# A change to a kernel

A Trainium2 kernel in raw Bass. Each change is traced through the code before it is run; then its result is given, and at the end why.

## The inputs

From the reference program:

~~~python
kernel_name = 'mk_gnn_ffn_d2_gnn_r32_cc86c4'
~~~

The reference program's inputs, by name, type and shape:

~~~text
x: float32 [256, 512]
src: int32 [4352]
dst: int32 [4352]
edge_attr_512: float32 [4352, 512]
L0_gnn_W: float32 [512, 512]
L0_gnn_b: float32 [512]
L0_gnn_diffusion_weights: float32 [4]
L0_ffn_Wr: float32 [512, 4]
L0_ffn_br: float32 [4]
L0_ffn_Wgate: float32 [4, 512, 4]
L0_ffn_bgate: float32 [4, 4]
L0_ffn_W1: float32 [16, 512, 64]
L0_ffn_W3: float32 [16, 512, 64]
L0_ffn_W2: float32 [16, 64, 512]
L1_gnn_path_coeffs: float32 [64]
L1_gnn_path_indices: int32 [64, 3]
L1_ffn_controller: float32 [512, 16, 4]
L1_ffn_f1: float32 [512, 16, 4, 32]
L1_ffn_f2: float32 [16, 4, 32, 512]
~~~

## The kernel

This version passes the check below. Parts that the changes do not touch are left out, as marked.

~~~python
import concourse.bass as bass
from concourse import mybir
from contextlib import ExitStack
def graph_and_experts(nc, x, src, dst, edge, gnn_w, gnn_b, diff_w, wr, br, wgate, bgate,
                      w1, w3, w2, coef, paths, ctrl, f1, f2, out):
    F32, BF16, I32 = mybir.dt.float32, mybir.dt.bfloat16, mybir.dt.int32
    ALU, ACT, AX = mybir.AluOpType, mybir.ActivationFunctionType, mybir.AxisListType
    P = 128
    N, D = x.shape
    H = N // P
    KC = D // P
    E = src.shape[0]
    T = E // P
    NP = coef.shape[0]
    U = 32
    NS = D // U
    G = wr.shape[1]
    EX = wgate.shape[1]
    HC = w2.shape[0] // P
    STEPS = diff_w.shape[0] - 1
    TG = 16
    NG = N // TG
    ES = ctrl.shape[1]
    FC = f2.shape[0] // P
    EQ = ES // FC
    FE = P // EQ
    PH = P // TG
    ROWQ = 4
    RQ = P // ROWQ
    EQX = EX // ROWQ
    QF = FC // EQ
    GR = 32 // TG
    NR = P // 32
    BLOCKS = [10, 14, 10]
    FIRST = [0, 10, 24]
    KEPT = [8, 6, 4]
    PT = 4
    PE_TILES = BLOCKS[0]
    PT2 = [k - PT for k in KEPT]
    ROW_PATHS = -(-NP // 3)
    COL_PATHS = -(-NP // 6)
    assert NS ** 6 <= 2 ** 24
    LEAD, REST_LEAD = 6, 11
    NB = len(BLOCKS)
    QT = -(-PE_TILES // 4)
    BMAX = max(BLOCKS)
    LATE = FIRST[2]
    SLOTS = 12
    OWN_SLOTS, XN_SLOTS, PART_SLOTS = 5, 2, 3
    DR = 5
    BEHIND = 14
    DIRECT = [16, 16, 0]
    SPLIT = 5
    OH_A, OH_B = 5, 9
    assert sum(BLOCKS) == T and STEPS == 3
    with ExitStack() as ctx:
        def sb(name, shape, dt=F32):
            return ctx.enter_context(nc.sbuf_tensor(name, shape, dt))
        def sem(name):
            return ctx.enter_context(nc.semaphore(name))
        psum = ctx.enter_context(nc.psum_tensor("psum", [P, 8 * 512], F32))
        bank = [psum[:, i * 512:(i + 1) * 512] for i in range(8)]
        def path_sums(k):
            return psum[:, 4 * 512:].rearrange("p (s e) -> p s e", e=PT * U)[:, bass.ds(k, 1), :].rearrange("p o e -> p (o e)")
        def more_sums(b, k):
            n = PT2[b] * U
            return psum[:, 0:NS * n].rearrange("p (s e) -> p s e", e=n)[:, bass.ds(k, 1), :].rearrange("p o e -> p (o e)")
        xs = sb("xs", [P, H, D])
        xn = sb("xn", [P, H, D])
        edges = sb("edges", [P, T, D])
        src_t = sb("src_t", [P, H, PE_TILES * P], BF16)
        xn_rows = nc.dram_tensor("xn_rows", [N, D], F32, kind="Internal").ap()
        big = sb("big", [P, (2 * BLOCKS[0] + BLOCKS[1] + BLOCKS[1] - KEPT[1]) * D + T * N // 2 + 2 * T + 3 * NP])
        prod = sb("prod", [P, OWN_SLOTS, BMAX, U])
        dst_oh = sb("dst_oh", [P, DR, N])
        xparts = sb("xparts", [P, 3, H, D], BF16)
        ident = sb("ident", [P, P])
        iota_b = sb("iota_b", [P, N], BF16)
        node_id = sb("node_id", [P, H])
        zero_b = sb("zero_b", [P, P], BF16)
        coef_b = sb("coef_b", [P, NP])
        path_w = sb("path_w", [1, ROW_PATHS + 2 * COL_PATHS], I32)
        idx_f = sb("idx_f", [P, 2, T])
        stats = sb("stats", [P, H, 6])
        mv = sb("mv", [P, H, 2])
        rstd = sb("rstd", [P, H])
        root = sb("root", [P, H + 1])
        eps = sb("eps", [P, 1])
        small = prod[:].rearrange("p s t u -> p (s t u)")
        def extra_slots(room, n):
            return room[:, 0:n * BMAX * U].rearrange("p (s t u) -> p s t u", s=n, u=U)
        slots = [prod[:, i] for i in range(OWN_SLOTS)]
        for room, n in ((xn[:].rearrange("p h d -> p (h d)"), XN_SLOTS),
                        (xparts[:].rearrange("p k h d -> p (k h d)").bitcast(F32), PART_SLOTS),
                        (src_t[:].rearrange("p h n -> p (h n)").bitcast(F32), SLOTS - OWN_SLOTS - XN_SLOTS - PART_SLOTS)):
            slots += [extra_slots(room, n)[:, i] for i in range(n)]
        def slot(n):
            return slots[n % SLOTS]
        def direct(b, p):
            return p < DIRECT[b]
        def carve(base, dt_size=4):
            at = [0]
            flat = base
            def take(shape, dt=F32):
                n = 1
                for s in shape:
                    n *= s
                words = n if dt != BF16 else (n + 1) // 2
                v = flat[:, at[0]:at[0] + words]
                at[0] += words
                assert at[0] <= flat.shape[1], (at[0], flat.shape)
                if dt != F32:
                    v = v.bitcast(dt)
                names = "abcd"[:len(shape)]
                if len(shape) > 1:
                    v = v.rearrange(f"p ({' '.join(names)}) -> p {' '.join(names)}",
                                    **{c: s for c, s in zip(names, shape)})
                return v
            return take
        take = carve(big[:, :])
        w_sb = take([KC, D])
        w1_sb = take([KC, w1.shape[1]])
        w3_sb = take([KC, w3.shape[1]])
        w2_sb = take([HC, D])
        src_oh = take([T, N], BF16)
        take = carve(big[:, :])
        x1g = [take([BLOCKS[0], D]), take([BLOCKS[1], D])]
        late_sums = take([BLOCKS[1] - KEPT[1], D])
        sum_room = [take([BLOCKS[0], D]), late_sums]
        dst_ohb = take([T, N], BF16)
        idx_i = take([2, T], I32)
        path_i = take([NP, 3], I32)[0:1]
        kept_sums = [sum_room[0][:, 0:KEPT[0], :], x1g[1][:, 0:KEPT[1], :], sum_room[0][:, 0:KEPT[2], :]]
        rest_sums = [sum_room[0][:, KEPT[0]:, :], sum_room[1], sum_room[0][:, KEPT[2]:, :]]
        take = carve(x1g[1][:, KEPT[1]:, :].rearrange("p t f -> p (t f)"))
        sum_parts = take([SPLIT, 3, D], BF16)
        late = edges[:, LATE:T, :].rearrange("p t f -> p (t f)")
        take = carve(late)
        xnT = take([KC, N])
        bias_b = take([D])
        eye = take([H, N])
        adj = take([H, N])
        cur = take([H, D])
        cmat = take([H, N])
        link_b = take([H, N], BF16)
        rsum = take([H, 1])
        rinv = take([H, 1])
        w0sum = take([H, 1])
        series, series2 = (xparts[:, k].rearrange("p h d -> p (h d)").bitcast(F32).rearrange("p (h n) -> p h n", h=H)
                           for k in range(2))
        src_bc = carve(small)([PE_TILES * P], BF16)
        rest = carve(small)([H, D])
        take = carve(late)
        take([KC, N])
        hT = take([HC, N])
        gate = [take([N]), take([N])]
        twT = take([N])
        spread = take([HC * P])[:, 0:EQX * (HC * P // EX)].rearrange("p (e n) -> p e n", e=EQX)
        src_b = take([T], BF16)
        ident_b = take([P], BF16)
        dw_b = take([STEPS + 1])
        route_bias = take([G + EX])
        tw_sb = take([H * EX])
        w_cat = take([KC, G + EX])
        take = carve(edges[:, 0:LATE, :].rearrange("p t f -> p (t f)"))
        f1_sb = take([KC, f1.shape[1]])
        f2_lo = take([6, D])
        ctrl_sb = take([KC, ES])
        f2_hi = carve(late)([FC - 6, D])
        take = carve(big[:, :])
        set_of, row_sets, row_group = take([EQ]), take([P // EQ]), take([PH])
        group_of, pair_of = take([PH]), take([GR])
# ... lines 173 to 185 left out
        def load_words(engine, lo, n):
            regs = [engine.alloc_register(f"{engine.engine.name}_word{load_words.made + i}") for i in range(n)]
            load_words.made += n
            engine.load(regs, path_w[0:1, lo:lo + n])
            return [engine.snap(r, donate=True, min_val=0, max_val=NS ** 6 - 1) for r in regs]
        load_words.made = 0
        def moved(engine, value, top):
            reg = engine.alloc_register(f"{engine.engine.name}_moved{load_words.made}")
            load_words.made += 1
            engine.reg_mov(reg, value)
            return engine.snap(reg, donate=True, min_val=0, max_val=top)
        def move_word(engine, words, i):
            words[i] = moved(engine, words[i], NS ** 6 - 1)
        def column(word, field):
            v = word
            if field:
                v = v // NS ** field
            if field < 5:
                v = v % NS
            return nc.s_assert_within(v, 0, NS - 1,
                                      skip_runtime_bounds_check_because="segment numbers are below the segments")
        def segment(ap, seg):
            return ap.rearrange("p t (s u) -> p t s u", u=U)[:, :, bass.ds(seg, 1), :].rearrange("p t o u -> p t (o u)")
        def first_column(words, p):
            return column(words[p % ROW_PATHS], 2 * (p // ROW_PATHS))
        def out_column(words, p):
            return column(words[p % ROW_PATHS], 2 * (p // ROW_PATHS) + 1)
        def single_column(words, p):
            return column(words[p // 6], p % 6)
        def scatter_order(b):
            tiles = [FIRST[b] + i % BLOCKS[b] for i in range(KEPT[b], KEPT[b] + BLOCKS[b])]
            return [(FIRST[b] + i, t) for i, t in enumerate(tiles)]
        def tile_sums(b, t):
            i = t - FIRST[b]
            return kept_sums[b][:, i, :] if i < KEPT[b] else rest_sums[b][:, i - KEPT[b], :]
        def scatter_paths(b):
            n = BLOCKS[b - 1] if b else 0
            return [1 + i * (NP - 4) // n for i in range(n)]
        scatter_tile = {n: t for b in range(NB) for n, t in scatter_order(b)}
        split_tiles = [t for _, t in scatter_order(NB - 1)][BLOCKS[NB - 1] - SPLIT:]
        def gather_bank(t):
            return bank[(0, 1, 2, 4, 5, 6, 7, 3)[t % 8]]
        def copied_before(t):
            return (t + 1) // 2
        def sum_banks(b):
            return [4, 5, 6, 7] + list(range(PT2[b]))
        def banks_before(b):
            return sum(len(sum_banks(i)) for i in range(b))
        def rows_bank(q, h):
            return bank[(6, 7, 0, 1, 2, 3, 4, 5)[H * q + h]]
        def f2_sb(c):
            return f2_lo[:, c, :] if c < 6 else f2_hi[:, c - 6, :]
# ... lines 238 to 244 left out
        chain = sem("chain")
        var_ready, root_ready = sem("var_ready"), sem("root_ready")
        xn_ready, xnT_ps, xnT_ready = sem("xn_ready"), sem("xnT_ps"), sem("xnT_ready")
# ... lines 248 to 262 left out
        block_ps, block_out = sem("block_ps"), sem("block_out")
        scattered, x3_ready = sem("scattered"), sem("x3_ready")
        half_done = sem("half_done")
# ... lines 266 to 276 left out
        def halves(ap):
            return ap.rearrange("(h p) f -> p h f", p=P)
        def rows(ap):
            return ap.rearrange("(c p) n -> p c n", p=P)
        edge_v = edge.rearrange("(p t) f -> p t f", p=P)
        @block.sync
        def _(sp):
            sp.dma_start(idx_i[:, 0], src.rearrange("(p t) -> p t", p=P)).then_inc(idx_in, 16)
            sp.dma_start(idx_i[:, 1], dst.rearrange("(p t) -> p t", p=P)).then_inc(idx_in, 16)
            sp.dma_start(xs[:], halves(x)).then_inc(x_in, 16)
            sp.dma_start(w_sb, rows(gnn_w)).then_inc(w_in, 16)
            sp.dma_start(bias_b, gnn_b.rearrange("(o n) -> o n", o=1).broadcast_to([P, D])).then_inc(bias_in, 16)
# ... lines 289 to 298 left out
            for b in range(NB - 1):
                t = FIRST[b]
                sp.dma_start(edges[:, t:t + BLOCKS[b], :], edge_v[:, t:t + BLOCKS[b], :]).then_inc(edge_in[b], 16)
            for h in range(H):
                sp.wait_ge(xn_ready, 2 * H + h + 1)
                sp.dma_start(xn_rows[h * P:(h + 1) * P, :], xn[:, h, :]).then_inc(xn_out, 16)
            for i, t in enumerate(range(LATE, T, 2)):
                sp.wait_ge(mults, 20 + 8 * i)
# ... lines 307 to 319 left out
            for h in range(H):
                sp.wait_ge(fin, h + 1)
                sp.dma_start(halves(out)[:, h, :], xs[:, h, :]).then_inc(stored, 16)
            sp.wait_ge(stored, 16 * H)
        @block.gpsimd
        def _(pool):
            def eye_of(ap, base, made_at):
                pool.wait_ge(made, made_at)
                return nc.gpsimd.affine_select(out=ap, in_=ap, compare_op=ALU.not_equal, fill=1.0, base=base,
                                               pattern=[[-1, ap.shape[-1]]], channel_multiplier=1)
            nc.gpsimd.memset(ident[:], 0.0).then_inc(made, 1)
            nc.gpsimd.memset(ident_b, 0.0).then_inc(made, 1)
            nc.gpsimd.memset(eye, 0.0).then_inc(made, 1)
            nc.gpsimd.memset(zero_b[:], 0.0).then_inc(const, 1)
            nc.gpsimd.iota(iota_b[:], pattern=[[1, N]], base=0, channel_multiplier=0,
                           allow_small_or_imprecise_dtypes=True).then_inc(const, 1)
            nc.gpsimd.iota(node_id[:], pattern=[[P, H]], base=0, channel_multiplier=1,
                           allow_small_or_imprecise_dtypes=True).then_inc(const, 1)
            nc.gpsimd.memset(eps[:], 1e-5).then_inc(const, 1)
            eye_of(ident[:], 0, 1).then_inc(const, 1)
            eye_of(ident_b, 0, 2).then_inc(const, 1)
            for h in range(H):
                eye_of(eye[:, h, :], P * h, 3).then_inc(const, 1)
            pool.wait_ge(xn_ready, 2 * H)
            nc.gpsimd.memset(spread, 0.0).then_inc(made, 1)
            for j in range(ROWQ):
# ... lines 346 to 349 left out
            def gather_rows(b):
                if b == 1:
                    pool.wait_ge(xn_out, 16 * H)
                else:
                    pool.wait_ge(mults, NP * (b - 1))
                for i in range(BLOCKS[b]):
                    nc.gpsimd.indirect_dma_start(
                        out=x1g[b % 2][:, i, :], out_offset=None, in_=xn_rows,
                        in_offset=bass.IndirectOffsetOnAxis(ap=idx_i[:, 0, FIRST[b] + i:FIRST[b] + i + 1], axis=0))\
                        .then_inc(row_in[b], 16)
# ... lines 360 to 366 left out
            nc.gpsimd.iota(tie.rearrange("p (g t) -> p g t", t=TG), pattern=[[0, PH], [1, TG]], base=0,
                           channel_multiplier=0, allow_small_or_imprecise_dtypes=True).then_inc(sel_ready, 1)
            se_v = select.rearrange("k (c g e) -> k c g e", g=PH, e=EQ)
            for h in range(H):
# ... lines 371 to 375 left out
        def _(act):
            def root_of_variance(n, h):
                act.wait_ge(var_ready, H * n + h + 1)
                nc.scalar.activation(root[:, h:h + 1], mv[:, h, 1:2], ACT.Sqrt, bias=eps[:]).then_inc(root_ready, 1)
            def copy_xnT(stage, to):
                act.wait_ge(xnT_ps, 2 * stage + 1)
                nc.scalar.activation(to[:, 0:2, :].rearrange("p c n -> p (c n)"), bank[0], ACT.Copy)\
                    .then_inc(xnT_ready, 1)
            act.wait_ge(const, 4)
            def copy_broadcast(lo, hi):
                for q in range(lo, hi):
                    n = min(4, PE_TILES - 4 * q) * P
                    act.wait_ge(bc_ps, q + 1)
                    nc.scalar.activation(src_bc[:, q * 512:q * 512 + n], bank[6 + q % 2][:, 0:n], ACT.Copy)\
                        .then_inc(bc_copied, 1)
# ... lines 391 to 395 left out
            act.wait_ge(xnT_ps, 2)
            nc.scalar.activation(xnT[:, 2:4, :].rearrange("p c n -> p (c n)"), bank[1], ACT.Copy).then_inc(xnT_ready, 1)
            act.wait_ge(xnT_ready, 2)
            for h in range(H):
                act.wait_ge(diff_ps, h + 1)
                nc.scalar.activation(xn[:, h, :], bank[6 + h], ACT.Relu, scale=rinv[:, h, :]).then_inc(relu_done, 1)
            for h in range(H):
                root_of_variance(1, h)
# ... lines 404 to 412 left out
            for h in range(H):
                root_of_variance(2, h)
                act.wait_ge(xn_ready, 2 * H + h + 1)
                nc.scalar.activation(xparts[:, 0, h, :], xn[:, h, :], ACT.Copy).then_inc(part_a, 1)
                act.wait_ge(part_r, 2 * h + 1)
                nc.scalar.activation(xparts[:, 1, h, :], rest[:, h, :], ACT.Copy).then_inc(part_a, 1)
            def copy_gathered(t):
                act.wait_ge(gat_ps, t + 1)
                nc.scalar.activation(x1g[0][:, t, :], gather_bank(t), ACT.Copy).then_inc(gathered, 1)
            def one_hot(n):
                if n >= DR:
                    act.wait_ge(scattered, n - DR + 1)
                nc.scalar.activation(dst_oh[:, n % DR, :], dst_ohb[:, scatter_tile[n], :], ACT.Copy).then_inc(dst_made, 1)
            def scattered_at(n):
                b = max(i for i in range(NB) if FIRST[i] <= n)
                return NP * (b + 1) + scatter_paths(b + 1)[n - FIRST[b]]
            words = []
            def scale(n):
# ... lines 431 to 434 left out
                if p == DIRECT[b]:
                    act.wait_ge(edge_in[b], 16 if b < NB - 1 else 16 * (BLOCKS[b] // 2))
                if b and (p % 6 == 0 or p == DIRECT[b]):
                    move_word(act, words, p // 6)
                act.wait_ge(psums, n + 1 - SLOTS)
                act.wait_ge(sums, n + 1 - SLOTS)
                nc.scalar.activation(slot(n)[:, 0:BLOCKS[b], :],
                                     segment(edges[:, FIRST[b]:FIRST[b] + BLOCKS[b], :], single_column(words, p)),
                                     ACT.Copy, scale=coef_b[:, p:p + 1]).then_inc(scaled, 1)
            def copy_sums(b, lo, hi):
                if b >= 2:
                    act.wait_ge(scattered, FIRST[b - 1])
                for i, q in enumerate(sum_banks(b)[lo:hi], lo):
                    act.wait_ge(block_ps, banks_before(b) + i + 1)
                    if i < PT:
                        nc.scalar.activation(
                            kept_sums[b][:, 0:PT, i * P:(i + 1) * P].rearrange("p t (k u) -> p k t u", u=U),
                            bank[q].rearrange("p (k t u) -> p k t u", t=PT, u=U), ACT.Copy).then_inc(block_out, 1)
                    else:
                        w = D // PT2[b]
                        nc.scalar.activation(
                            kept_sums[b][:, PT:KEPT[b], (i - PT) * w:(i - PT + 1) * w].rearrange("p t (k u) -> p k t u", u=U),
                            bank[q].rearrange("p (k t u) -> p k t u", t=PT2[b], u=U), ACT.Copy).then_inc(block_out, 1)
            act.wait_ge(small_in, 16 * 5)
            act.wait_ge(onehot, 2 * T)
            for n in range(DR):
                one_hot(n)
            for t in range(0, BLOCKS[0], 2):
                copy_gathered(t)
            for n in range(NP * NB):
                b, p = n // NP, n % NP
                if b == 1 and p == 0:
                    copy_sums(0, 0, 8)
                if b == 2 and p == 0:
                    act.wait_ge(scattered, FIRST[1])
                    for i in range(BLOCKS[b] - KEPT[b]):
                        nc.scalar.activation(rest_sums[b][:, i, :], zero_b[:, 0:1].broadcast_to([P, D]), ACT.Copy)\
                            .then_inc(cleared[b], 1)
                for m in range(DR, T - SPLIT):
                    if scattered_at(m - DR) + BEHIND == n:
                        one_hot(m)
                if not direct(b, p):
                    scale(n)
                if b == 2 and p == LEAD - 1:
                    copy_sums(1, 0, PT)
                if b == 2 and p == REST_LEAD - 1:
                    copy_sums(1, PT, 8)
            for m in range(DR, T - SPLIT):
                if scattered_at(m - DR) + BEHIND >= NP * NB:
                    one_hot(m)
            copy_sums(NB - 1, 0, 8)
            act.wait_ge(sums, NP * NB)
            act.wait_ge(block_out, banks_before(NB))
            for i in range(SPLIT + 1):
                if i < SPLIT:
                    nc.scalar.activation(sum_parts[:, i, 0, :], tile_sums(NB - 1, split_tiles[i]), ACT.Copy).then_inc(hi_done, 1)
                if i:
                    act.wait_ge(left_done, i)
                    nc.scalar.activation(sum_parts[:, i - 1, 1, :], tile_sums(NB - 1, split_tiles[i - 1]), ACT.Copy)\
                        .then_inc(mid_done, 1)
            for h in range(H):
                root_of_variance(3, h)
            copy_xnT(2, xnT2)
            for i in range(0, H * NR, 2):
                act.wait_ge(y_ps, i + 1)
                nc.scalar.activation(yT[:, :, :, 8 * i:8 * i + 8].rearrange("p k c n -> p (k c) n"),
                                     bank[i].rearrange("p (a n) -> p a n", n=GR * EQ), ACT.Copy).then_inc(y_even, 1)
            for k in range(2):
                act.wait_ge(hidT_ps, k + 1)
                nc.scalar.activation(hid_bd[:, 8 * k:8 * k + 8, :].rearrange("p c n -> p (c n)"), bank[4 + k], ACT.Copy)\
                    .then_inc(bd_made, 1)
            for q in range(QF):
                act.wait_ge(rows_ps, H * q + 1)
                nc.scalar.activation(made_rows[:, q, 0, :], rows_bank(q, 0), ACT.Copy).then_inc(rows_h0, 1)
        @block.vector
        def _(dve):
            links = [0]
            lns = [0]
            def link(ins):
                links[0] += 1
                ins.then_inc(chain, 1)
                dve.wait_ge(chain, links[0])
            def variance(h):
                link(nc.vector.bn_stats(out=stats[:, h, :], in_=xs[:, h, :]))
                nc.vector.bn_aggr(out=mv[:, h, :], in_=stats[:, h, :]).then_inc(var_ready, 1)
            def normalise(h):
                lns[0] += 1
                dve.wait_ge(root_ready, lns[0])
                link(nc.vector.reciprocal(rstd[:, h:h + 1], root[:, h:h + 1]))
                nc.vector.tensor_scalar(xn[:, h, :], xs[:, h, :], mv[:, h, 0:1], rstd[:, h:h + 1],
                                        ALU.subtract, ALU.mult).then_inc(xn_ready, 1)
            def copy_xnT(stage, to):
                dve.wait_ge(xnT_ps, 2 * stage + 2)
                nc.vector.tensor_copy(to[:, 2:4, :].rearrange("p c n -> p (c n)"), bank[1]).then_inc(xnT_ready, 1)
            def one_hots(lo, hi):
                for t in range(lo, hi):
                    nc.vector.tensor_scalar(src_oh[:, t, :], iota_b[:], idx_f[:, 0, t:t + 1], None, ALU.is_equal)\
                        .then_inc(onehot, 1)
                    nc.vector.tensor_scalar(dst_ohb[:, t, :], iota_b[:], idx_f[:, 1, t:t + 1], None, ALU.is_equal)\
                        .then_inc(onehot, 1)
            dve.wait_ge(idx_in, 32)
            nc.vector.tensor_copy(idx_f[:], idx_i).then_inc(idx_ready, 1)
            nc.vector.tensor_copy(src_b, idx_i[:, 0]).then_inc(idx_ready, 1)
            dve.wait_ge(idx_ready, 2)
            dve.wait_ge(const, 3)
            one_hots(0, OH_A)
            dve.wait_ge(x_in, 16)
            for h in range(H):
                variance(h)
            one_hots(OH_A, OH_B)
            for h in range(H):
                normalise(h)
            one_hots(OH_B, T)
            dve.wait_ge(onehot, 2 * T)
            for h in range(H):
                dve.wait_ge(cnt_ps, 1)
                nc.vector.tensor_scalar(link_b[:, h, :], bank[4 + h][:, 0:N], 0.5, None, ALU.is_gt).then_inc(link_ready, 1)
            def src_one_hots(lo, hi):
                for q in range(lo, hi):
                    n = min(4, PE_TILES - 4 * q) * P
                    dve.wait_ge(bc_copied, q + 1)
                    for h in range(H):
                        nc.vector.tensor_scalar(src_t[:, h, q * 512:q * 512 + n], src_bc[:, q * 512:q * 512 + n],
                                                node_id[:, h:h + 1], None, ALU.is_equal).then_inc(src_made, 1)
# ... lines 559 to 561 left out
            for h in range(H):
                last = nc.vector.scalar_tensor_tensor(out=adj[:, h, :], in0=bank[0][:, h * N:(h + 1) * N], scalar=0.5,
                                                      in1=eye[:, h, :], op0=ALU.is_gt, op1=ALU.add,
                                                      accum_out=rsum[:, h, :])
                last.then_inc(adj_ready, 1)
# ... lines 567 to 572 left out
            dve.wait_ge(h_ps, 1)
            nc.vector.tensor_tensor(cur[:, 0, :], bank[2], bias_b, ALU.add).then_inc(h_ready, 1)
            src_one_hots(1, 2)
            dve.wait_ge(s2_ps, 1)
            for h in range(H):
                nc.vector.scalar_tensor_tensor(out=series2[:, h, :], in0=bank[1][:, h * N:(h + 1) * N], scalar=dw_b[:, 3:4],
                                               in1=series2[:, h, :], op0=ALU.mult, op1=ALU.add).then_inc(series2_ready, 1)
            nc.vector.tensor_scalar(series, adj, dw_b[:, 1:2], None, ALU.mult).then_inc(chain, 1)
            nc.vector.tensor_scalar(w0sum, rsum, dw_b[:, 0:1], None, ALU.mult).then_inc(chain, 1)
# ... lines 582 to 586 left out
            dve.wait_ge(h_ps, 2)
            nc.vector.tensor_tensor(cur[:, 1, :], bank[3], bias_b, ALU.add).then_inc(h_ready, 1)
            src_one_hots(2, 3)
            dve.wait_ge(s3_ps, 1)
# ... lines 591 to 601 left out
            R = H * (1 + G)
            sm = [0]
            def room(n):
                v = small[:, sm[0]:sm[0] + n]
                sm[0] += n
                return v
# ... lines 608 to 620 left out
            def pairs():
                return room(R * G * G).rearrange("p (r i j) -> p r i j", i=G, j=G)
# ... lines 623 to 659 left out
                def part(lo, n):
                    return path_w[:, lo:lo + n].rearrange("o (n k) -> o n k", k=1)
# ... lines 662 to 679 left out
            def hidden(c):
                dve.wait_ge(gated, c + 1)
                nc.vector.tensor_tensor(hT[:, c, :], gate[c % 2], bank[2 + c % 4][:, N:2 * N], ALU.mult).then_inc(hid, 1)
# ... lines 683 to 695 left out
            for h in range(H):
                dve.wait_ge(down_ps, h + 1)
                nc.vector.tensor_tensor(xs[:, h, :], xs[:, h, :], bank[2 + h], ALU.add).then_inc(x2_ready, 1)
                dve.wait_ge(x2_ready, h + 1)
                variance(h)
                normalise(h)
                for k in range(2):
                    dve.wait_ge(part_a, 2 * h + k + 1)
                    dve.wait_ge(xn_ready, 2 * H + h + 1)
                    if k:
                        dve.wait_ge(part_r, 2 * h + 1)
# ... lines 707 to 711 left out
            for t in range(1, BLOCKS[0], 2):
                dve.wait_ge(gat_ps, t + 1)
                nc.vector.tensor_copy(x1g[0][:, t, :], gather_bank(t)).then_inc(gathered_odd, 1)
            dve.wait_ge(gathered_odd, BLOCKS[0] // 2)
            words += [[None] * len(words[0]) for _ in range(1, NB)]
            def multiply(n):
# ... lines 718 to 732 left out
                if direct(b, p):
# ... lines 734 to 736 left out
                    nc.vector.scalar_tensor_tensor(
                        out=v, in0=segment(xg[:, 0:tiles, :], first_column(words[b], p)), scalar=coef_b[:, p:p + 1],
                        in1=segment(edges[:, FIRST[b]:FIRST[b] + tiles, :], i2), op0=ALU.mult, op1=ALU.mult).then_inc(mults, 1)
                    return
                dve.wait_ge(scaled, sum(not direct(*divmod(m, NP)) for m in range(n + 1)))
                nc.vector.tensor_tensor(v, segment(xg[:, 0:tiles, :], first_column(words[b], p)), v, ALU.mult).then_inc(mults, 1)
            def add(n):
                b, p = divmod(n, NP)
                if p == 0:
                    dve.wait_ge(mults, n + 1)
                    dve.wait_ge(cleared[b], 1 if b < NB - 1 else BLOCKS[b] - KEPT[b])
                if n:
                    dve.wait_ge(sums, n)
                v = segment(rest_sums[b], out_column(words[b], p))
                nc.vector.tensor_tensor(v, v, slot(n)[:, KEPT[b]:BLOCKS[b], :], ALU.add).then_inc(sums, 1)
            multiply(0)
            for n in range(NP * NB):
                if n + 1 < NP * NB:
                    multiply(n + 1)
                add(n)
            for i in range(SPLIT + 1):
                if i < SPLIT:
                    v = tile_sums(NB - 1, split_tiles[i])
                    dve.wait_ge(hi_done, i + 1)
                    nc.vector.tensor_tensor(v, v, sum_parts[:, i, 0, :], ALU.subtract).then_inc(left_done, 1)
                if i:
                    dve.wait_ge(mid_done, i)
                    nc.vector.tensor_tensor(sum_parts[:, i - 1, 2, :], tile_sums(NB - 1, split_tiles[i - 1]),
                                            sum_parts[:, i - 1, 1, :], ALU.subtract).then_inc(lo_done, 1)
            dve.wait_ge(mults, NP * NB)
            def fold(to, of, k):
                return nc.vector.tensor_reduce(to.rearrange("p (e o) -> p e o", o=1), of.rearrange("p (a e) -> p e a", e=k), AX.X,
                                               ALU.add)
            def count_runs(to, of, k):
                return nc.vector.tensor_reduce(to.rearrange("p (e o) -> p e o", o=1), of.rearrange("p (e a) -> p e a", e=k), AX.X,
                                               ALU.add)
            link(fold(set_of, ident[:], EQ))
            link(count_runs(row_sets, ident[:], P // EQ))
            link(fold(row_group, row_sets, PH))
            link(count_runs(group_of, ident[:], PH))
            fold(pair_of, group_of, GR).then_inc(row_masks, 1)
            nc.vector.tensor_copy(set_wide.rearrange("p (e f) -> p e f", f=FE),
                                  set_of.rearrange("p (e o) -> p e o", o=1).broadcast_to([P, EQ, FE])).then_inc(row_masks, 1)
            nc.vector.tensor_copy(group_wide.rearrange("p (g t) -> p g t", t=TG),
                                  row_group.rearrange("p (g o) -> p g o", o=1).broadcast_to([P, PH, TG])).then_inc(row_masks, 1)
            for h in range(H):
                dve.wait_ge(half_done, h + 1)
                nc.vector.tensor_tensor(xs[:, h, :], xs[:, h, :], bank[2 + h], ALU.add).then_inc(x3_ready, 1)
                if h:
                    normalise(h - 1)
                dve.wait_ge(x3_ready, h + 1)
                variance(h)
            normalise(H - 1)
            copy_xnT(2, xnT2)
            dve.wait_ge(sel_ready, 3)
            dve.wait_ge(lg_ps, 1)
            link(nc.vector.scalar_tensor_tensor(out=logit, in0=tie, scalar=1e-6 / (TG - 1), in1=bank[4][:, 0:P],
                                                op0=ALU.mult, op1=ALU.add))
            lg = logit.rearrange("p (g t) -> p g t", t=TG)
            tp = top.rearrange("p (g o) -> p g o", o=1)
            link(nc.vector.tensor_reduce(tp, lg, AX.X, ALU.max))
            nc.vector.tensor_tensor(permT.rearrange("p (g t) -> p g t", t=TG), lg, tp.broadcast_to([P, PH, TG]), ALU.is_equal)\
                .then_inc(perm_ready, 1)
            dve.wait_ge(perm_ready, 1)
            nc.vector.tensor_copy(permT_b, permT).then_inc(perm_ready, 1)
            dve.wait_ge(row_masks, 3)
            dve.wait_ge(pt_ps, 1)
            for k in range(GR):
                nc.vector.tensor_scalar(perm_r[:, :, :, k, :].rearrange("p h c e -> p (h c) e"),
                                        bank[5][:, 0:P].rearrange("p (c e) -> p c e", e=EQ), pair_of[:, k:k + 1], None, ALU.mult)\
                    .then_inc(bd_ready, 1)
            for i in range(1, H * NR, 2):
                dve.wait_ge(y_ps, i + 1)
                nc.vector.tensor_copy(yT[:, :, :, 8 * i:8 * i + 8].rearrange("p k c n -> p (k c) n"),
                                      bank[i].rearrange("p (a n) -> p a n", n=GR * EQ)).then_inc(y_odd, 1)
            for h in range(H):
                dve.wait_ge(pf_ps, h + 1)
                nc.vector.tensor_tensor(
                    back[:, h], bank[h].rearrange("p (a n) -> p a n", n=P),
                    group_wide.rearrange("p (a n) -> p a n", a=1).broadcast_to([P, QF, P]), ALU.mult).then_inc(back_ready, 1)
# ... lines 817 to 825 left out
            for h in range(H):
                dve.wait_ge(res_ps, h + 1)
                nc.vector.tensor_tensor(xs[:, h, :], xs[:, h, :], bank[6 + h], ALU.add).then_inc(fin, 1)
        @block.tensor
        def _(pe):
            mm = nc.tensor.matmul
            def keep_warm(to, n):
                for _ in range(n):
                    mm(to[:, 0:N], zero_b[:], iota_b[:], start=True, stop=True)
            def transpose_xn(stage):
                for h in range(H):
                    if stage:
                        keep_warm(bank[5], ((34, 6), (18, 12))[stage - 1][h])
                    pe.wait_ge(xn_ready, H * (stage if stage < 2 else 3) + h + 1)
                    for kc in range(KC):
                        last = nc.tensor.transpose(bank[kc // 2][:, (kc % 2) * N + h * P:(kc % 2) * N + (h + 1) * P],
# ... lines 842 to 849 left out
            def broadcast(q):
                if q >= 2:
                    pe.wait_ge(bc_copied, q - 1)
                for t in range(4 * q, min(4 * q + 4, PE_TILES)):
                    last = mm(bank[6 + q % 2][:, (t % 4) * P:(t % 4 + 1) * P], src_b[:, t:t + 1].broadcast_to([P, P]),
                              ident_b, start=True, stop=True)
                last.then_inc(bc_ps, 1)
            def count(lo, hi):
                for t in range(lo, hi):
                    pe.wait_ge(onehot, 2 * (t + 1))
                    for h in range(H):
                        last = mm(bank[4 + h][:, 0:N], src_oh[:, t, h * P:(h + 1) * P], dst_ohb[:, t, :],
                                  start=t == 0, stop=t == T - 1)
                if hi == T:
                    last.then_inc(cnt_ps, 1)
# ... lines 865 to 871 left out
            def project(h, lo, hi):
                for kc in range(lo, hi):
                    last = mm(bank[2 + h], xnT[:, kc, h * P:(h + 1) * P], w_sb[:, kc, :], start=kc == 0, stop=kc == KC - 1)
                if hi == KC:
                    last.then_inc(h_ps, 1)
            def square(to, left, right, done, ready):
                for h in range(H):
                    for c in range(H):
                        pe.wait_ge(ready, c + 1)
                        last = mm(to[:, h * N:(h + 1) * N], left[:, c, h * P:(h + 1) * P], right[:, c, :],
                                  start=c == 0, stop=c == H - 1)
                last.then_inc(done, 1)
# ... lines 884 to 913 left out
            for c in range(HC):
                if c >= 4:
                    pe.wait_ge(hid, c - 3)
                for n, w in enumerate((w1_sb, w3_sb)):
                    for kc in range(KC):
                        last = mm(bank[2 + c % 4][:, n * N:(n + 1) * N], w[:, kc, c * P:(c + 1) * P], xnT[:, kc, :],
                                  start=kc == 0, stop=kc == KC - 1)
                last.then_inc(up_ps, 1)
                if c == 4:
                    pe.wait_ge(tw_ready, H)
                    for h in range(H):
                        last = nc.tensor.transpose(bank[7][0:EX, h * P:(h + 1) * P], tw_sb[:, h * EX:(h + 1) * EX], ident[:])
                    last.then_inc(twT_ps, 1)
                if c == 5:
                    pe.wait_ge(twT_ready, ROWQ)
                    pe.wait_ge(sel_ready, 1)
                    for i in range(HC // ROWQ):
                        for j in range(ROWQ):
                            last = mm(bank[(0, 1, 6, 7)[j]][:, i * N:(i + 1) * N],
                                      spread[j * RQ:j * RQ + EX, 2 * i:2 * i + 2, :].rearrange("k e n -> k (e n)"),
                                      twT[j * RQ:j * RQ + EX, :], start=True, stop=True)
                            if i == HC // ROWQ - 1:
                                last.then_inc(tw_ps, 1)
            pe.wait_ge(w2_in, 16)
            for h in range(H):
                for c in range(HC):
                    if h == 0 and c % 2 == 0:
                        pe.wait_ge(hid_w, c // 2 + 1)
                    last = mm(bank[2 + h], hT[:, c, h * P:(h + 1) * P], w2_sb[:, c, :], start=c == 0, stop=c == HC - 1)
                last.then_inc(down_ps, 1)
            def gather_part(t, h, k):
                last = mm(gather_bank(t), src_t[:, h, t * P:(t + 1) * P], xparts[:, k, h, :],
                          start=h == 0 and k == 0, stop=h == H - 1 and k == 2)
                if h == H - 1 and k == 2:
                    last.then_inc(gat_ps, 1)
            def gather(t):
                if t % 2 == 0:
                    pe.wait_ge(gathered, copied_before(t - 7))
                else:
                    pe.wait_ge(gathered_odd, (t - 7) // 2)
                for h in range(H):
                    for k in range(3):
                        gather_part(t, h, k)
            def scatter(b, n, t):
                if n == FIRST[b]:
                    pe.wait_ge(sums, NP * (b + 1))
                if t == FIRST[b] or n == 0:
                    pe.wait_ge(block_out, banks_before(b + 1))
                pe.wait_ge(dst_made, n + 1)
                for h in range(H):
                    last = mm(bank[2 + h], dst_oh[:, n % DR, h * P:(h + 1) * P], tile_sums(b, t), start=n == 0, stop=False)
                last.then_inc(scattered, 1)
            def scatter_split(i):
                pe.wait_ge(lo_done, i + 1)
                for h in range(H):
                    for k in range(3):
                        last = mm(bank[2 + h], dst_ohb[:, split_tiles[i], h * P:(h + 1) * P], sum_parts[:, i, k, :],
                                  start=False, stop=i == SPLIT - 1 and k == 2)
                    if i == SPLIT - 1:
                        last.then_inc(half_done, 1)
            pe.wait_ge(src_made, 2 * QT)
            pe.wait_ge(part_a, 2)
            pe.wait_ge(part_r, 2)
            pe.wait_ge(x2_ready, 1)
            for t in range(8):
                if t == 7:
                    pe.wait_ge(x2_ready, H)
                for k in range(3):
                    gather_part(t, 0, k)
            for k in range(3):
                pe.wait_ge((part_a, part_a, part_r)[k], (3, 4, 4)[k])
                for t in range(8):
                    gather_part(t, 1, k)
            for t in range(8, BLOCKS[0]):
                gather(t)
            pe.wait_ge(packed, 3)
            words = load_words(pe, ROW_PATHS + COL_PATHS, COL_PATHS)
            for b in range(NB):
                scatters = scatter_order(b - 1) if b else []
                scatter_at = scatter_paths(b)
                if b == 0:
                    pe.wait_ge(gathered, copied_before(BLOCKS[0]))
                    pe.wait_ge(gathered_odd, BLOCKS[0] // 2)
                for i, q in enumerate(sum_banks(b)):
                    if b:
                        pe.wait_ge(block_out, banks_before(b - 1) + i + 1)
                    mm(bank[q], zero_b[:], dst_ohb[:, 0:2, :].rearrange("p t n -> p (t n)"), start=True, stop=False)
                    for _ in range(2 if b else 0):
                        mm(bank[4][:, 0:N], zero_b[:], iota_b[:], start=False, stop=False, skip_group_check=True)
                for p in range(NP):
                    if b and p % 6 == 0:
# ... lines 1005 to 1007 left out
                    product = slot(NP * b + p)
                    last = mm(path_sums(to), ident[:], product[:, 0:PT].rearrange("p t u -> p (t u)"),
                              start=False, stop=False, skip_group_check=True)
                    if KEPT[b] > PT:
                        last = mm(more_sums(b, to), ident[:], product[:, PT:KEPT[b]].rearrange("p t u -> p (t u)"),
                                  start=False, stop=False, skip_group_check=True)
                    last.then_inc(psums, 1)
                    if KEPT[b] > PT and b and p % 2:
                        mm(bank[4][:, 0:N], zero_b[:], iota_b[:], start=False, stop=False, skip_group_check=True)
                    if p in scatter_at:
                        scatter(b - 1, *scatters[scatter_at.index(p)])
                for q in sum_banks(b):
                    mm(bank[q], zero_b[:], dst_ohb[:, 0:2, :].rearrange("p t n -> p (t n)"), start=False, stop=True).then_inc(block_ps, 1)
            pe.wait_ge(sums, NP * NB)
            for n, t in scatter_order(NB - 1)[:BLOCKS[NB - 1] - SPLIT]:
                scatter(NB - 1, n, t)
            for i in range(SPLIT):
                scatter_split(i)
            transpose_xn(2)
            pe.wait_ge(ctrl_in, 16)
            for kc in range(KC):
                for h in range(H):
                    last = mm(bank[4][h * ES:(h + 1) * ES, 0:P], ctrl_sb[:, kc, :], xnT2[:, kc, h * P:(h + 1) * P],
                              start=kc == 0, stop=kc == KC - 1)
            last.then_inc(lg_ps, 1)
            keep_warm(bank[7], 14)
            pe.wait_ge(perm_ready, 1)
            nc.tensor.transpose(bank[5][:, 0:P], permT, ident[:]).then_inc(pt_ps, 1)
            keep_warm(bank[7], 5)
            pe.wait_ge(bd_ready, GR)
            for h in range(H):
                for kc in range(KC):
                    for r in range(NR):
                        last = mm(bank[NR * h + r][:, kc * P:(kc + 1) * P], xn[32 * r:32 * r + 32, h, kc * P:(kc + 1) * P],
                                  perm_r[32 * r:32 * r + 32, h].rearrange("p c g e -> p (c g e)"), start=True, stop=True)
                        if kc == KC - 1:
                            last.then_inc(y_ps, 1)
            pe.wait_ge(y_even, 1)
            pe.wait_ge(y_odd, 1)
            pe.wait_ge(perm_ready, 2)
            for q in range(QF):
                for h in range(H):
                    last = mm(bank[h][:, q * P:(q + 1) * P], select[h * ES:(h + 1) * ES, q * P:(q + 1) * P],
                              permT_b[h * ES:(h + 1) * ES, :], start=True, stop=True)
                    if q == QF - 1:
                        last.then_inc(pf_ps, 1)
            pe.wait_ge(y_even, 2)
            keep_warm(bank[2], 10)
            pe.wait_ge(y_even, H * NR // 2)
            pe.wait_ge(y_odd, H * NR // 2)
            pe.wait_ge(f1_in, 16 * 2 * KC)
            for k in range(2):
                for i in range(EQ):
                    for kc in range(KC):
                        for j in range(2):
                            c = 8 * k + 2 * i + j
                            last = mm(bank[2 + k][64 * j:64 * j + 64, i * P:(i + 1) * P], yT[:, kc, c, :],
                                      f1_sb[:, kc, c * P:(c + 1) * P], start=kc == 0, stop=kc == KC - 1)
                last.then_inc(in_ps, 1)
            for k in range(2):
# ... lines 1068 to 1070 left out
                for i in range(EQ):
                    last = nc.tensor.transpose(bank[4 + k][:, i * P:(i + 1) * P], hid_x[:, k, i, :], ident[:])
                last.then_inc(hidT_ps, 1)
            keep_warm(bank[6], 2)
# ... lines 1075 to 1090 left out
def kernel(**inputs):
# ... lines 1092 to 1095 left out
    E, D, HID = a["L0_ffn_W1"].shape
# ... lines 1097 to 1107 left out
    args = [nc.dram_tensor(f"in_{k}", v.shape, mybir.dt.from_np(v.dtype), kind="ExternalInput").ap()
            for k, v in arrays.items()]
    out = nc.dram_tensor("out", a["x"].shape, mybir.dt.float32, kind="ExternalOutput").ap()
# ... lines 1111 to 1114 left out
~~~

## The check

Each version is built for the chip and then run in the instruction-level simulator with its race detector on. The run must end, and the outputs must be finite and agree with the reference within bounds. A version can fail by a data race, a semaphore race, a deadlock, NaN or inf, wrong values, a read of memory that it has not written, or a refusal by the build. The simulator fills memory that was never written with NaN and refuses most reads of bytes that still belong to an earlier tile. The race detector takes semaphore waits and drains, with what follows from them, as order. Queue order serves between TensorE's matmuls and transposes, except in the row-tile case below; on another engine it does not order a compute instruction's write after an earlier compute instruction's read, whatever the distance. It also counts as data races, when nothing orders them, two engines on one PSUM bank and 32-partition quadrant, reads included; two matmuls from different row tiles of one tiling mode into one bank and quadrant; and two Pool instructions in which different Q7 cores both read or both write the same 16 partitions, the cores being counted from each operand's start partition. A wait on an engine's compute instruction covers its earlier compute instructions. Most reads of SBUF or PSUM bytes last written under another tensor's name are refused, padding included.

## Change 1, to the kernel above

~~~diff
--- before.py
+++ after.py
@@ -50,7 +50,8 @@
     DR = 5
     BEHIND = 14
     DIRECT = [16, 16, 0]
-    SPLIT = 5
+    SPLIT = 9
+    KEPT_AT = BLOCKS[2] - KEPT[2] - (BLOCKS[2] - SPLIT)
     OH_A, OH_B = 5, 9
     assert sum(BLOCKS) == T and STEPS == 3
     with ExitStack() as ctx:
@@ -132,7 +133,7 @@
         path_i = take([NP, 3], I32)[0:1]
         kept_sums = [sum_room[0][:, 0:KEPT[0], :], x1g[1][:, 0:KEPT[1], :], sum_room[0][:, 0:KEPT[2], :]]
         rest_sums = [sum_room[0][:, KEPT[0]:, :], sum_room[1], sum_room[0][:, KEPT[2]:, :]]
-        take = carve(x1g[1][:, KEPT[1]:, :].rearrange("p t f -> p (t f)"))
+        take = carve(x1g[1].rearrange("p t f -> p (t f)"))
         sum_parts = take([SPLIT, 3, D], BF16)
         late = edges[:, LATE:T, :].rearrange("p t f -> p (t f)")
         take = carve(late)
@@ -482,10 +483,13 @@
             for m in range(DR, T - SPLIT):
                 if scattered_at(m - DR) + BEHIND >= NP * NB:
                     one_hot(m)
-            copy_sums(NB - 1, 0, 8)
             act.wait_ge(sums, NP * NB)
-            act.wait_ge(block_out, banks_before(NB))
+            act.wait_ge(scattered, FIRST[2])
             for i in range(SPLIT + 1):
+                if i == 2:
+                    copy_sums(NB - 1, 0, 8)
+                if i == KEPT_AT:
+                    act.wait_ge(block_out, banks_before(NB))
                 if i < SPLIT:
                     nc.scalar.activation(sum_parts[:, i, 0, :], tile_sums(NB - 1, split_tiles[i]), ACT.Copy).then_inc(hi_done, 1)
                 if i:
@@ -493,6 +497,8 @@
                     nc.scalar.activation(sum_parts[:, i - 1, 1, :], tile_sums(NB - 1, split_tiles[i - 1]), ACT.Copy)\
                         .then_inc(mid_done, 1)
             for h in range(H):
+                act.wait_ge(half_done, h + 1)
+                nc.scalar.activation(xs[:, h, :], bank[2 + h], ACT.Copy).then_inc(x3_ready, 1)
                 root_of_variance(3, h)
             copy_xnT(2, xnT2)
             for i in range(0, H * NR, 2):
@@ -514,14 +520,14 @@
                 links[0] += 1
                 ins.then_inc(chain, 1)
                 dve.wait_ge(chain, links[0])
-            def variance(h):
-                link(nc.vector.bn_stats(out=stats[:, h, :], in_=xs[:, h, :]))
+            def variance(h, of=xs[:]):
+                link(nc.vector.bn_stats(out=stats[:, h, :], in_=of[:, h, :]))
                 nc.vector.bn_aggr(out=mv[:, h, :], in_=stats[:, h, :]).then_inc(var_ready, 1)
-            def normalise(h):
+            def normalise(h, of=xs[:]):
                 lns[0] += 1
                 dve.wait_ge(root_ready, lns[0])
                 link(nc.vector.reciprocal(rstd[:, h:h + 1], root[:, h:h + 1]))
-                nc.vector.tensor_scalar(xn[:, h, :], xs[:, h, :], mv[:, h, 0:1], rstd[:, h:h + 1],
+                nc.vector.tensor_scalar(xn[:, h, :], of[:, h, :], mv[:, h, 0:1], rstd[:, h:h + 1],
                                         ALU.subtract, ALU.mult).then_inc(xn_ready, 1)
             def copy_xnT(stage, to):
                 dve.wait_ge(xnT_ps, 2 * stage + 2)
@@ -779,14 +785,11 @@
                                   set_of.rearrange("p (e o) -> p e o", o=1).broadcast_to([P, EQ, FE])).then_inc(row_masks, 1)
             nc.vector.tensor_copy(group_wide.rearrange("p (g t) -> p g t", t=TG),
                                   row_group.rearrange("p (g o) -> p g o", o=1).broadcast_to([P, PH, TG])).then_inc(row_masks, 1)
+            x3 = psum[:, 2 * 512:4 * 512].rearrange("p (h d) -> p h d", h=H)
             for h in range(H):
                 dve.wait_ge(half_done, h + 1)
-                nc.vector.tensor_tensor(xs[:, h, :], xs[:, h, :], bank[2 + h], ALU.add).then_inc(x3_ready, 1)
-                if h:
-                    normalise(h - 1)
-                dve.wait_ge(x3_ready, h + 1)
-                variance(h)
-            normalise(H - 1)
+                variance(h, x3)
+                normalise(h, x3)
             copy_xnT(2, xnT2)
             dve.wait_ge(sel_ready, 3)
             dve.wait_ge(lg_ps, 1)
@@ -959,9 +962,12 @@
                     pe.wait_ge(sums, NP * (b + 1))
                 if t == FIRST[b] or n == 0:
                     pe.wait_ge(block_out, banks_before(b + 1))
+                if n == 0:
+                    for h in range(H):
+                        mm(bank[2 + h], ident[:], xs[:, h, :], start=True, stop=False)
                 pe.wait_ge(dst_made, n + 1)
                 for h in range(H):
-                    last = mm(bank[2 + h], dst_oh[:, n % DR, h * P:(h + 1) * P], tile_sums(b, t), start=n == 0, stop=False)
+                    last = mm(bank[2 + h], dst_oh[:, n % DR, h * P:(h + 1) * P], tile_sums(b, t), start=False, stop=False)
                 last.then_inc(scattered, 1)
             def scatter_split(i):
                 pe.wait_ge(lo_done, i + 1)
@@ -1035,6 +1041,7 @@
             nc.tensor.transpose(bank[5][:, 0:P], permT, ident[:]).then_inc(pt_ps, 1)
             keep_warm(bank[7], 5)
             pe.wait_ge(bd_ready, GR)
+            pe.wait_ge(x3_ready, H)
             for h in range(H):
                 for kc in range(KC):
                     for r in range(NR):
~~~

### Trace

1. Hunks in order.
- `SPLIT` goes from 5 to 9; `KEPT_AT` = 10 − 4 − (10 − 9) = 5. This touches `split_tiles`, the one-hot range and the tail loops.
- `sum_parts` [9, 3, D] bf16 is carved from the start of `x1g[1]`, over `kept_sums[1]`.
- ScalarE: a new wait on `scattered`; `copy_sums(2, 0, 8)` moves to i = 2, the `block_out` wait to i = 5.
- ScalarE: a new copy `bank[2 + h]` → `xs[:, h, :]` after `half_done`; it now increments `x3_ready`.
- `variance` and `normalise` gain a source argument `of`.
- VectorE: the add into `xs` and its `x3_ready` wait go; statistics and normalisation read `x3`, PSUM banks 2 and 3.
- TensorE: at n = 0 an identity matmul of `xs` opens banks 2 and 3; the scatters use `start=False`.
- TensorE: `pe.wait_ge(x3_ready, H)` before the `y_ps` matmuls.

2. Sizes and space. `bank[2 + h]` is added to `xs[:, h, :]`, so D = 512. `mm(bank[q], zero_b, dst_ohb[:, 0:2, :])` fills a 512-column bank with 2N columns, so N = 256 and H = 2. `sum_parts` takes (9·3·512 + 1)//2 = 6912 words; `x1g[1]` holds 14·512 = 7168. The assert in `carve` holds. All views belong to tensor `big`, so no name changes.

3. Split tiles. `scatter_order(2)` yields tiles 24 + i % 10 for i = 4..13: 28, 29, 30, 31, 32, 33, 24, 25, 26, 27, with n = 24..33. `split_tiles` is [1:] = 29..33, 24..27. Tile 28 (n = 24) stays a plain scatter. Index 5 is tile 24, the first kept tile, which matches `KEPT_AT` = 5. The wait `block_out >= banks_before(3)` = 8 + 6 + 4 = 18 comes before ScalarE reads it, and `copy_sums` at i = 2 has been issued earlier on that queue. Tiles 29..33 are rest sums, covered by `act.wait_ge(sums, NP * NB)`.

4. Can `sum_parts` overwrite bytes still being read? Words 0..3071 are `kept_sums[1]`, read by the block-1 scatters n = 18..23. `scattered` reaches 24 after n = 23, and `act.wait_ge(scattered, FIRST[2])` waits for 24. The gathered rows of block 1 were read by multiplies whose products the adds consume; `sums >= NP * NB` is on VectorE and covers its earlier instructions. Block 2 uses `x1g[b % 2]` = `x1g[0]` in the printed gather; the choice of `xg` inside `multiply` is left out. VectorE writes part 2 after `mid_done`, which follows both ScalarE waits, so those writes inherit the order.

5. One-hots and deadlock. `range(DR, T - SPLIT)` is now 5..24, so `dst_made` ends at 25. The last plain scatter, n = 24, needs `dst_made >= 25`, which is met. `one_hot(24)` needs `scattered >= 20`, reached inside block 2's path loop. `scatter(2, 24, 28)` has t = 28 ≠ `FIRST[2]` and n ≠ 0, so it needs no `block_out`. `copy_sums(2)` needs `block_ps` = 15..18, incremented before `pe.wait_ge(sums, NP * NB)`. The chain `hi_done` → `left_done` → `mid_done` → `lo_done` counts 9 each, and TensorE only consumes `lo_done`. No cycle forms. `transpose_xn(2)` warms `bank[5]` after `scatter_split(8)`, whose `lo_done >= 9` follows `copy_sums(2)` on ScalarE, so the sum banks are drained.

6. The identity seed. At n = 0 TensorE has waited `block_out >= 8` and `sums >= NP`. `copy_sums(0)` reads banks 4–7 and 0–3, so banks 2 and 3 are free. Block 1 uses banks 4–7, 0, 1 and block 2 uses 4–7, which leaves the group undisturbed. The last write of `xs` is the VectorE add with `x2_ready`, and `pe.wait_ge(x2_ready, H)` precedes. Operands are fp32 SBUF, 128×128 by 128×512, one bank of output. `start=True` clears the written-bits and the matmul sets all 512 columns, so the later `start=False` scatters accumulate: the bank ends as x2 plus the sums, the value of the removed add.

7. The new ScalarE write of `xs`. TensorE's read in step 6 precedes `half_done` in TensorE order. VectorE's earlier reads (`normalise` of stage 2) precede `lo_done`, hence `half_done`. The final add waits `res_ps`, downstream of `pe.wait_ge(x3_ready, H)`; the lines that increment `res_ps` are left out. That same wait orders the `y_ps` writes into banks 2 and 3 after ScalarE's reads, and `xn_ready >= 8` in `transpose_xn(2)` orders them after VectorE's.

8. Who reads bank 2 once `half_done` = 1? ScalarE: `act.wait_ge(half_done, h + 1)`, then `activation(xs[:, h, :], bank[2 + h], ACT.Copy)`. VectorE: `dve.wait_ge(half_done, h + 1)`, then `bn_stats(out=stats[:, h, :], in_=of[:, h, :])` with `of` = `x3`. `x3[:, 0, :]` is columns 1024..1535, bank 2, all 128 partitions. Is either read ordered after the other? ScalarE's waits before the copy are `left_done >= 9` and `half_done >= 1`; both come from instructions earlier than `bn_stats`. Its `var_ready` wait stands in `root_of_variance(3, 0)`, after the copy. VectorE's waits before `bn_stats` are `mid_done >= 9`, which covers ScalarE only up to the last `sum_parts` copy, `mults`, `chain` and `half_done`. The line `dve.wait_ge(x3_ready, h + 1)` went with the removed block. Nothing orders the two reads. The Trainium skill, page "PSUM — Partial Sum Buffer", states that two engines on one bank and quadrant collide, a ScalarE read against a VectorE read included, and the check counts that pair as a data race.

9. The rest of that loop. `normalise(0, x3)` waits `root_ready`, incremented by the square root that follows the copy on ScalarE, so its read of bank 2 is ordered. For h = 1, ScalarE copies bank 3 after `half_done >= 2` and the root of half 0. VectorE's `bn_stats` on bank 3 follows `root_ready` of half 0, which does not cover the later copy. The same unordered pair repeats on bank 3. While VectorE reads bank 2, TensorE writes only bank 3, a different bank. Each VectorE instruction has one PSUM tensor input, with pointer scalars in SBUF, which is legal; for `bn_stats` from PSUM specifically the Trainium skill does not say.

10. Weighing. Space, counts, the overlay of `sum_parts`, the seed and the semaphore chains close. The unordered ScalarE and VectorE reads of bank 2, both released by `half_done` = 1, have no ordering on any schedule, and bank 3 repeats the fault. No earlier fault was found; a build refusal of the PSUM operand is only possible. The forecast is a data race on PSUM bank 2 between the ScalarE copy and `bn_stats`.

Verdict before the run: it fails with a data race (chance of passing: 4 in 100).

### Result

The version failed with a data race.

~~~text
PsumBankConflict: PSUM bank conflict (core 0): Activation READ(psum) and the earlier DVE READ(psum) both use PSUM bank 2, partitions 0-31, and nothing orders them: the earlier instruction is DVE instruction #616 and engine Activation is only synchronized with DVE instructions through #608.
Prior Instruction I-8314 : DVE BNStats wait:S[half_done]>=1 out=[dt.float32@stats_set:[[12, 128], [1, 6]]] in=[dt.float32@psum_set+1024:[[4096, 128], [1, 512]]]  update:S[chain]++1
Current Instruction I-2666 : ACT Activation wait:S[half_done]>=1 out=[dt.float32@xs_set:[[1024, 128], [1, 512]]] in=[dt.float32@psum_set+1024:[[4096, 128], [1, 512]], 0, 1, 0] func=ActivationFunctionType.Copy  update:S[x3_ready]++1
~~~

## Trying a fix

Steps 8 and 9 found this: DVE #616 is the `bn_stats` of bank 2, while Activation is synchronized only through #608. The copy needs a `var_ready` wait before it; the square root after it already holds back `normalise`. Bank 3 gets the same wait through `h`.

~~~diff
--- before.py
+++ after.py
@@ -499,4 +499,5 @@
             for h in range(H):
                 act.wait_ge(half_done, h + 1)
+                act.wait_ge(var_ready, H * 3 + h + 1)
                 nc.scalar.activation(xs[:, h, :], bank[2 + h], ACT.Copy).then_inc(x3_ready, 1)
                 root_of_variance(3, h)
~~~

With H = 2 the new waits are 7 and 8, reached by `bn_aggr` after each `bn_stats`. The copy then follows that read, and `root_ready` puts `normalise` after the copy, so each bank has one reader at a time. No cycle arises, since `variance` needs only `half_done` and the chain. The remaining risk is a hidden fault in left-out lines, such as a tensor carved from `big` over the enlarged `sum_parts`; it seems small. Chance of passing: 88 in 100.

The patched version passed the check.

The pass confirms that the `var_ready` wait orders both pairs under the check, though not on a chip, where it was not run. It is a cure: 7 and 8 count the `bn_aggr` that follows each `bn_stats`. It gives up the copy's overlap with the statistics, which was the fault, and for bank 3 also the legal overlap of the copy with `normalise(0, x3)` on bank 2; `normalise` still waits for the copy of its own bank. The sentence that `variance` needs only `half_done` and the chain holds for h = 0. For h = 1 it also stands behind `normalise(0, x3)` and its `root_ready` wait, which needs only half 0, so there is still no cycle. The forecast guessed at left-out views of `big`; no run tested those alone.

## Why change 1 failed

The deciding rule stands in the message and in the Trainium skill, "PSUM — Partial Sum Buffer": two engines on one bank and quadrant collide even when both only read. On a chip, reads that overlap end the run with status 1004 and mostly return wrong data. Before the change only VectorE's add read these two banks at that point, and ScalarE worked from `mv` in SBUF.

The trace in hindsight. Step 8 decided it, and the run bore it out. One sentence of step 9 is false: while VectorE reads bank 2, TensorE does not write only bank 3, because `transpose_xn(2)` issues `keep_warm` into `bank[5]` before its `xn_ready` wait; that is another bank, so the forecast stands. The message names bank 2 only, so no run showed the bank 3 pair of step 9; the patched version orders it by `var_ready` >= 8. The result settles the doubt of steps 9 and 10: the build accepts `bn_stats` from PSUM. Step 4 rested on the left-out choice of `xg` in `multiply`, step 7 on the left-out increments of `res_ps`. Step 2 inferred D = 512, N = 256 and H = 2; the `xs` pattern `[[1024, 128], [1, 512]]` fits. The patched version keeps those parts, and it passed in the simulator only.

To carry over. When a change lets a second engine read a PSUM result in place, list every access to that bank and quadrant, TensorE's writes included, and check that completion waits, direct or through a chain, order each pair from two different engines; a shared wait on the producing matmul orders neither reader against the other.
